# A change to a kernel

A Trainium2 kernel in raw Bass. Each change is traced through the code before it is run; then its result is given, and at the end why.

## The inputs

From the reference program:

~~~python
kernel_name = 'mk_seq_preln_d2_jaxref_r4_e1b466'
~~~

The reference program's inputs, by name, type and shape:

~~~text
L0_attn_x: float32 [1, 2048, 512]
L0_attn_W_xproj: float32 [96, 512]
L0_attn_W_dt: float32 [512, 64]
L0_attn_b_dt: float32 [512]
L0_attn_A_log: float32 [512, 16]
L0_attn_D_param: float32 [512]
L0_ffn_SU_ug: float32 [512]
L0_ffn_SU_dp: float32 [2048]
L0_ffn_Wscale_ug: float32 [4096]
L0_ffn_Wscale_dp: float32 [512]
L0_ffn_W_up: float32 [2048, 512]
L0_ffn_W_gate: float32 [2048, 512]
L0_ffn_W_down: float32 [512, 2048]
L1_attn_W_in: float32 [2048, 512]
L1_attn_conv_w: float32 [1024, 1024]
L1_attn_W_x: float32 [160, 1024]
L1_attn_W_dt: float32 [1024, 128]
L1_attn_b_dt: float32 [1024]
L1_attn_D: float32 [1024]
L1_attn_W_out: float32 [512, 1024]
L1_ffn_gate_w: float32 [64, 512]
L1_ffn_wg: float32 [64, 512, 192]
L1_ffn_wu: float32 [64, 512, 192]
L1_ffn_wd: float32 [64, 192, 512]
~~~

## The kernel

This version passes the check below. Parts that the changes do not touch are left out, as marked.

~~~python
import numpy as np
T, D = 2048, 512
P = 128
CH = 512
NCH = T // CH
TT = CH // P
KT = D // P
NS = 16
R = 64
F0 = 2048
M0 = F0 // P
HALF = M0 // 2
I1 = 1024
M1 = I1 // P
E, TOPK, CAP, FE = 64, 8, 128, 192
FH = FE // 2
ROW = D + E + 1
# ... lines 18 to 23 stand in the diff
    v = i[:, None] & i[None, :]
    odd = np.zeros((n, n), np.int64)
# ... lines 26 to 28 left out
H4 = hadamard(4).astype(int)
def build(nc, a):
# ... lines 31 to 35 left out
    ds = bass.ds
    top = ExitStack()
    sem = lambda n: top.enter_context(nc.semaphore(n))
    def wait(eng, s, v):
        if not (isinstance(v, int) and v <= 0):
            eng.wait_ge(s, v)
    def sb(ctx, name, shape, dt=fp32):
        return ctx.enter_context(nc.sbuf_tensor(name, shape, dt))
    def chunk(tensor, c):
        return tensor[ds(c * CH, CH), :].rearrange("(t p) d -> p t d", p=P)
    acc = [a["acc0"], a["acc1"]]
    class Norm:
        def __init__(self, n):
            self.bn = sem(n + "_bn")
            self.mv = sem(n + "_mv")
            self.ve = sem(n + "_ve")
            self.rs = sem(n + "_rs")
            self.xn = sem(n + "_xn")
            self.tp = sem(n + "_tp")
            self.xT = sem(n + "_xT")
            self.lo = sem(n + "_lo")
    with top:
        S_const = sem("constants_ready")
# ... lines 59 to 67 left out
        def norm_stats(dve, n, c, src):
# ... lines 69 to 71 left out
            dve.wait_ge(S_const, 1)
# ... lines 73 to 76 left out
        def norm_rstd(pool, n, c):
            pool.wait_ge(S_const, 1)
            pool.wait_ge(n.mv, c + 1)
            nc.gpsimd.tensor_tensor(ve[:, :], mv[:, :, 1], eps[:, :], ALU.add).then_inc(n.ve, 1)
            pool.wait_ge(n.ve, c + 1)
            nc.gpsimd.tensor_tensor(rs[:, :], ve[:, :], neghalf[:, :], ALU.pow).then_inc(n.rs, 1)
        def normalize(n, t, dst, src):
            return nc.vector.tensor_scalar(dst, src[:, t, :], mv[:, t, 0:1], rs[:, t:t + 1],
# ... lines 85 to 92 stand in the diff
            sel = sb(A, "sel", [P, 2 * NS], f32r)
            self32 = sb(A, "self32", [P, 2 * NS])
            vec = sb(A, "vec", [P, 3 * KT + 3 * M0])
            b_dt, dpar, su_ug = vec[:, 0:KT], vec[:, KT:2 * KT], vec[:, 2 * KT:3 * KT]
# ... lines 97 to 100 left out
            cs = sb(A, "cs", [P, M0])
            state = sb(A, "state", [P, KT, NS])
            xin = sb(A, "xin", [P, TT, D])
# ... lines 104 to 107 left out
            dA = [sb(A, f"dA{i}", [P, KT, CH]) for i in range(2)]
            bx = [sb(A, f"bx{i}", [P, KT, CH]) for i in range(2)]
            dtr = xnt[0:R, 0, :]
# ... lines 111 to 127 stand in the diff
            S_sp = sem("sp_sum"); S_dl = sem("delta_ready"); S_u = sem("u_ready"); S_yi = sem("y_init")
            S_bb = sem("b_bcast"); S_cb = sem("c_bcast"); S_dA = sem("dA_ready"); S_bm = sem("bx_made")
# ... lines 130 to 159 stand in the diff
                                     (an[:, :, :], a["A_log"].rearrange("(k p) n -> p k n", p=P)),
                                     (had[:, :, :], a["had"].rearrange("p (s q) -> p s q", s=2)),
# ... lines 162 to 187 stand in the diff
                        pe.wait_ge(n.xn, 4 * c + t + 1)
# ... lines 189 to 212 stand in the diff
                        nc.tensor.matmul(PB[n % 2][:, :], sel[:, n:n + 1].to_broadcast([P, P]), xdr[:, :],
                                         start=True, stop=True).then_inc(S_bb, 1)
# ... lines 215 to 220 stand in the diff
                        for t in range(TT):
                            for k in range(KT):
                                last = nc.tensor.transpose(PF[t][:, k * P:(k + 1) * P], y[:, k, t * P:(t + 1) * P], ident[:, :])
                            last.then_inc(S_yT, 1)
                        for t in range(TT):
                            transposes(n2, c, t, HB[t])
# ... lines 227 to 282 stand in the diff
                    def evac(n, c, t, b, dst):
# ... lines 284 to 306 stand in the diff
                        last.then_inc(S_yi, 1)
                    def decay(c, n):
                        wait(act, S_sc, NS * c + n - 1)
                        for k in range(KT):
                            last = nc.scalar.activation(dA[n % 2][:, k, :], dl[:, k, :], ACT.Exp, scale=an[:, k, n:n + 1])
# ... lines 312 to 355 stand in the diff
                        head(c, f)
                        act.wait_ge(S_dl, c + 1)
# ... lines 358 to 365 stand in the diff
                    def norm(n, c, src):
                        norm_stats(dve, n, c, src)
                        dve.wait_ge(n.rs, c + 1)
                        for t in range(TT):
# ... lines 370 to 401 stand in the diff
                        if n == 0:
                            dve.wait_ge(S_u, c + 1)
                        nc.vector.tensor_tensor(b[:, :, :], u[:, :, :], PB[n % 2][:, :].unsqueeze(1).to_broadcast([P, KT, CH]),
                                                ALU.mult).then_inc(S_bm, 1)
                        dve.wait_ge(S_dA, i + 1)
                        dve.wait_ge(S_bm, i + 1)
                        for k in range(KT):
# ... lines 409 to 415 stand in the diff
                        dve.wait_ge(S_sv, i + 1)
                        nc.vector.tensor_tensor(b[:, :, :], b[:, :, :], PC[n % 2][:, :].unsqueeze(1).to_broadcast([P, KT, CH]),
                                                ALU.mult).then_inc(S_cm, 1)
                    def tail(c):
                        wait(dve, S_x2, 16 * c)
                        for t in range(TT):
                            dve.wait_ge(S_yT, 4 * c + t + 1)
                            nc.vector.tensor_tensor(x1[:, t, :], xin[:, t, :], PF[t][:, :], ALU.add).then_inc(S_x1, 1)
# ... lines 424 to 429 stand in the diff
                            dve.wait_ge(S_th, M0 * c + j + 1)
                            nc.vector.scalar_tensor_tensor(out=th[:, j % 2, :], in0=th[:, j % 2, :], scalar=1.0, in1=g[:, :],
# ... lines 432 to 447 stand in the diff
                    dve.wait_ge(S_w, 16 * 9)
                    dve.wait_ge(S_an, 1)
                    nc.vector.tensor_scalar(an[:, :, :], an[:, :, :], -1.0, None, ALU.mult).then_inc(S_an, 1)
                    nc.vector.tensor_scalar(gsh[:, :], wsg, 0.5 / D ** 0.5, None, ALU.mult).then_inc(S_cs, 1)
                    nc.vector.tensor_tensor(cs[:, :], wsg, wsu, ALU.mult).then_inc(S_cs, 1)
                    dve.wait_ge(S_cs, 2)
                    nc.vector.tensor_tensor(cs[:, :], cs[:, :], su_dp, ALU.mult).then_inc(S_cs, 1)
# ... lines 455 to 473 stand in the diff
                    def add(c, n):
                        i = NS * c + n
                        pool.wait_ge(S_cm, i + 1)
                        wait(pool, S_ya, i)
# ... lines 478 to 511 stand in the diff
            wz = sb(B, "wz", [P, 2, KT, I1], f32r)
            wo = sb(B, "wo", [P, 2, M1, D], f32r)
# ... lines 514 to 516 left out
            before = sb(B, "before", [P, P], bf16)
# ... lines 518 to 525 left out
            xT = sb(B, "xT", [P, 2, KT, CH], f32r)
# ... lines 527 to 538 left out
            S_w = sem("b_weights"); S_big = [sem("b_big0"), sem("b_big1")]; S_sm = sem("b_small")
            S_fm = sem("fold_mm"); S_fh = sem("fold_hi"); S_fl = sem("fold_lo"); S_wh = sem("weight_hi"); S_wl = sem("weight_lo")
            S_xb = sem("xb_in"); S_xr = sem("xr_in"); S_zm = sem("z_mm"); S_xm = sem("xc_mm"); S_tz = sem("z_tanh")
# ... lines 542 to 553 left out
            with nc.Block() as block:
# ... lines 555 to 664 left out
                def _(act):
                    def split_hi(c, t):
                        act.wait_ge(n3.tp, 4 * c + t + 1)
                        nc.scalar.activation(xT[:, 0, :, t * P:(t + 1) * P], BT[t % 2][:, :].rearrange("p (k q) -> p k q", k=KT),
                                             ACT.Copy).then_inc(n3.xT, 1)
# ... lines 670 to 709 left out
                def _(dve):
# ... lines 711 to 718 left out
                    def split_lo(c, t):
                        dve.wait_ge(n3.xT, 4 * c + t + 1)
                        hi = xT[:, 0, :, t * P:(t + 1) * P]
                        nc.vector.tensor_tensor(xT[:, 1, :, t * P:(t + 1) * P], BT[t % 2][:, :].rearrange("p (k q) -> p k q", k=KT),
                                                hi.bitcast(fp32), ALU.subtract).then_inc(n3.lo, 1)
# ... lines 724 to 861 left out
        C = ExitStack()
        with C:
# ... lines 864 to 872 left out
            tok = sb(C, "tok", [P, SLOTS], u32)
# ... lines 874 to 880 left out
            with nc.Block() as block:
# ... lines 882 to 900 left out
                def _(sp):
                    def load(q, i):
                        e = SLOTS * q + i
                        first = isinstance(q, int) and q == 0
# ... lines 905 to 917 left out
                def _(pe):
# ... lines 919 to 941 left out
                    def down(q, i):
# ... lines 943 to 962 left out
                def _(act):
# ... lines 964 to 973 left out
                    def down(q, i):
# ... lines 975 to 990 left out
                def _(dve):
                    def gated(q, i):
# ... lines 993 to 1026 left out
        with Dd:
# ... lines 1028 to 1031 left out
            with nc.Block() as block:
                @block.sync
                def _(sp):
                    for c in range(NCH):
                        sp.dma_start(pa[:, c], chunk(acc[0], c)).then_inc(S_ab[c], 16)
                        sp.dma_start(pb_[:, c], chunk(acc[1], c)).then_inc(S_ab[c], 16)
                    for c in range(NCH):
                        sp.wait_ge(S_s, c + 1)
                        sp.dma_start(chunk(a["out"][0], c), pa[:, c]).then_inc(S_out, 16)
                    sp.wait_ge(S_out, 16 * NCH)
                @block.vector
                def _(dve):
                    for c in range(NCH):
                        dve.wait_ge(S_ab[c], 32)
                        nc.vector.tensor_tensor(pa[:, c], pa[:, c], pb_[:, c], ALU.add).then_inc(S_s, 1)
def arrange(i):
# ... lines 1048 to 1064 left out
    m["ident"] = np.eye(P, dtype=np.float32)
    m["had"] = np.concatenate([h, -h], 1)
# ... lines 1067 to 1072 stand in the diff
    import concourse.bacc as bacc
    from concourse import mybir
    from concourse.bass_utils import run_bass_kernel_spmd
# ... lines 1076 to 1082 stand in the diff
    r = run_bass_kernel_spmd(nc, [{k + "_in": v for k, v in arrays.items()}], core_ids=[0])
    return r.results[0]["out"]
~~~

## The check

Each version is built for the chip and then run in the instruction-level simulator with its race detector on. The run must end, and the outputs must be finite and agree with the reference within bounds. A version can fail by a data race, a semaphore race, a deadlock, NaN or inf, wrong values, a read of memory that it has not written, or a refusal by the build. The simulator fills memory that was never written with NaN and refuses most reads of bytes that still belong to an earlier tile.

## Change 1, to the kernel above

~~~diff
--- before.py
+++ after.py
@@ -18,6 +18,7 @@
 NROWS = T + P
 FAR = 1.0e6
 EPS = 1e-5
+RING = 3
 SLOTS = 4
 def hadamard(n):
     i = np.arange(n)
@@ -85,8 +86,8 @@
                                            ALU.subtract, ALU.mult).then_inc(n.xn, 1)
         A = ExitStack()
         with A:
-            wug = sb(A, "wug", [P, KT, 2 * F0])
-            wdn = sb(A, "wdn", [P, M0, D])
+            wug = sb(A, "wug", [P, KT, 2 * F0], f32r)
+            ring = sb(A, "ring", [P, RING, 2 * D], f32r)
             had = sb(A, "had", [P, 2, P])
             wxp = sb(A, "wxp", [P, KT, P])
             wdt = sb(A, "wdt", [R, D])
@@ -111,17 +112,26 @@
             xdr = sb(A, "xdr", [P, CH], f32r)
             x1 = sb(A, "x1", [P, TT, D])
             wsdp = x1[:, TT - 1, :]
-            xn2T = sb(A, "xn2T", [P, KT, CH])
-            act8 = sb(A, "act8", [P, HALF, CH])
             th = sb(A, "th", [P, 2, CH])
-            raw = [act8[:, 4 * i:4 * i + 4, :] for i in range(2)]
+            with ExitStack() as prep_only:
+                raw_u = sb(prep_only, "raw_u", [P, 2, 4, 512])
+                raw_d = sb(prep_only, "raw_d", [P, 2, M0 * P])
+                staged = sb(prep_only, "staged", [P, 8, 512], f32r)
+            raw = [raw_u[:, i, :, :] for i in range(2)]
+            rawd, sums = raw_d[:, 0, :], raw_d[:, 1, :]
+            stage_u = [staged[:, i, :] for i in range(4)]
+            stage_d = [[staged[:, 4 + 2 * i + part, :] for part in range(2)] for i in range(2)]
+            xn2T = sb(A, "xn2T", [P, 2, KT, CH], f32r)
+            act8 = sb(A, "act8", [P, 2, HALF, CH], f32r)
             PB, PC, PF = bank[0:2], bank[2:4], bank[4:8]
             HB = [bank[0], bank[1], bank[2], bank[3]]
             n1, n2 = Norm("n1"), Norm("n2")
             S_x = sem("x_in"); S_w = sem("weights_in")
-            S_raw = [sem("raw_in0"), sem("raw_in1")]
-            S_wsc = sem("raw_scaled"); S_pmm = sem("prep_mm"); S_pev = sem("prep_ev")
-            S_bf = sem("butterfly"); S_bc = sem("butterfly_copied"); S_sel = sem("selectors")
+            S_raw = [sem("raw_in0"), sem("raw_in1")]; S_rawd = sem("raw_down_in")
+            S_wsc = sem("raw_scaled"); S_pmm = sem("prep_mm"); S_ph = sem("prep_hi"); S_pl = sem("prep_lo")
+            S_bf = sem("butterfly"); S_sel = sem("selectors")
+            S_su = [sem(f"up_stored{i}") for i in range(4)]; S_sd = [sem(f"down_stored{i}") for i in range(2)]
+            S_ring = [sem(f"ring_in{i}") for i in range(RING)]; S_dk = sem("down_block_used")
             S_an = sem("decay_rates"); S_cs = sem("scales_ready"); S_st0 = sem("state_zeroed")
             S_xd = sem("xdbl_mm"); S_hi = sem("xdbl_hi"); S_h2 = sem("xdbl_split"); S_dt = sem("dt_mm")
             S_abs = sem("sp_abs"); S_exp = sem("sp_exp"); S_ln = sem("sp_ln"); S_rel = sem("sp_relu")
@@ -130,30 +140,68 @@
             S_sc = sem("scanned"); S_sv = sem("state_saved"); S_cm = sem("h_weighted"); S_ya = sem("y_added")
             S_yT = sem("y_transposed"); S_x1 = sem("x1_made")
             S_g = sem("gate_mm"); S_up = sem("up_mm"); S_th = sem("tanh_done"); S_hg = sem("half_gated")
-            S_gt = sem("gated"); S_dm = sem("down_mm"); S_de = sem("down_added"); S_x2 = sem("x2_stored")
-            S_fill = sem("slots_filled"); S_z = sem("fill_tile")
-            fill = th[:, :, :].rearrange("p a b -> p (a b)")[:, 0:ROW]
-            ffn_steps = [("up", j) for j in range(HALF)] + [("down", 0)] + \
-                        [("up", j) for j in range(HALF, M0)] + [("down", 1)]
-            ffn_slots = [[s] for s in ffn_steps[:4]] + [[s] for s in ffn_steps[4:]] + [[], []]
-            GROUPS = 12
+            S_gt = sem("gated"); S_ah = sem("gated_hi"); S_al = sem("gated_lo")
+            S_dm = sem("down_mm"); S_de = sem("down_added"); S_x2 = sem("x2_stored")
+            S_fill = sem("slots_filled")
+            ups = lambda h: [[("up", HALF * h + j)] for j in range(HALF)]
+            downs = lambda h: [[("down", 4 * h + q), ("down", 4 * h + q + 1)] for q in (0, 2)]
+            ffn_slots = ups(0) + downs(0) + ups(1) + downs(1)
+            NSLOT = len(ffn_slots)
+            serves = [("up", j) for j in range(HALF)] + [("down", k) for k in range(HALF)] + \
+                     [("up", j) for j in range(HALF, M0)] + [("down", k) for k in range(HALF, M0)]
+            LOADS = len(serves)
+            per_chunk = [len(range(r, LOADS, RING)) for r in range(RING)]
+            load_of = {w: s for s, w in enumerate(serves)}
+            def ring_ready(pe, c, what):
+                s = load_of[what]
+                r = s % RING
+                pe.wait_ge(S_ring[r], 16 * (per_chunk[r] * c + s // RING + 1))
+                return ring[:, r, :]
+            kinds = ["u", "u", "d"] * 4
+            number_of = [kinds[:i].count(kinds[i]) for i in range(len(kinds))]
+            prep_slots = {2: 0} | {4 + n: n + 1 for n in range(len(kinds) - 1)}
             with nc.Block() as block:
                 @block.sync
                 def _(sp):
-                    def load_x(c):
-                        wait(sp, S_x1, 4 * c)
-                        sp.dma_start(xin[:, :, :], chunk(a["x"][0], c)).then_inc(S_x, 16)
-                    def raw_group(g):
-                        if g >= 2:
-                            sp.wait_ge(S_pmm, 4 * (g - 1))
-                        if g < 4:
-                            src = a["wdT"].rearrange("(m p) h -> p m h", p=P)[:, 4 * g:4 * g + 4, :]
+                    def load_raw(kind, g):
+                        if kind == "d":
+                            src = a["wdT"].rearrange("(m p) h -> p m h", p=P)[:, :, P * g:P * g + P]
+                            sp.dma_start(rawd.rearrange("p (m h) -> p m h", m=M0), src).then_inc(S_rawd, 16)
                         else:
-                            w = a["wgT"] if g < 8 else a["wuT"]
-                            b = g % 4
-                            src = w.rearrange("(k p) i -> p k i", p=P)[:, :, 512 * b:512 * b + 512]
-                        sp.dma_start(raw[g % 2], src).then_inc(S_raw[g % 2], 16)
-                    load_x(0)
+                            src = a["wgT" if g < 4 else "wuT"].rearrange("(k p) i -> p k i", p=P)[:, :, 512 * (g % 4):512 * (g % 4) + 512]
+                            sp.dma_start(raw[g % 2], src).then_inc(S_raw[g % 2], 16)
+                    def store_prep(i):
+                        g = number_of[i]
+                        for m in range(4):
+                            sp.wait_ge(S_pl, 4 * i + m + 1)
+                            if kinds[i] == "u":
+                                b = g % 4
+                                dst = a["w_up"].rearrange("(b j) p k w c -> b w k p j c", b=4)[b, g // 4, m]
+                                sp.dma_start(dst, stage_u[m].rearrange("p (j c) -> p j c", j=4).bitcast(fp32)).then_inc(S_su[m], 16)
+                            else:
+                                for part in range(2):
+                                    dst = a["w_down"].rearrange("(x m) p s (g c) -> m s g p x c", x=4, g=4)[m, part, g]
+                                    sp.dma_start(dst, stage_d[m % 2][part].rearrange("p (x c) -> p x c", x=4).bitcast(fp32)).then_inc(S_sd[m % 2], 16)
+                    def fill_slots(e, n):
+                        sp.dma_start(a["slots"][ds(e * P, n * P), :].rearrange("(e p) c -> p e c", p=P),
+                                     a["empty"].unsqueeze(1).to_broadcast([P, n, ROW])).then_inc(S_fill, 16)
+                    def zero_rows(c):
+                        sp.dma_start(chunk(acc[1], c), a["empty"][:, 0:D].unsqueeze(1).to_broadcast([P, TT, D])).then_inc(S_fill, 16)
+                    def load_ring(c, s, first=False):
+                        r = s % RING
+                        if not first:
+                            kind, j = serves[s - RING if s >= RING else max(range(r, LOADS, RING))]
+                            b = c if s >= RING else c - 1
+                            if kind == "up":
+                                sp.wait_ge(S_up, M0 * b + j + 1)
+                            elif j % HALF == HALF - 1:
+                                sp.wait_ge(S_dm, 8 * b + 4 * (j // HALF) + 4)
+                            else:
+                                sp.wait_ge(S_dk, 2 * (HALF - 1) * b + (HALF - 1) * (j // HALF) + j % HALF + 1)
+                        kind, j = serves[s]
+                        src = a["w_up"][j].rearrange("p k w c -> p (k w c)") if kind == "up" else a["w_down"][j].rearrange("p s h -> p (s h)")
+                        sp.dma_start(ring[:, r, :].bitcast(fp32), src).then_inc(S_ring[r], 16)
+                    sp.dma_start(xin[:, :, :], chunk(a["x"][0], 0)).then_inc(S_x, 16)
                     for dst, src in ((ident[:, :], a["ident"]), (wxp[:, :, 0:96], a["wxpT"].rearrange("(k p) e -> p k e", p=P)),
                                      (wxp[:, :, 96:P], a["wxpT"][:, 64:96].rearrange("(k p) e -> p k e", p=P)),
                                      (wdt[:, :], a["wdtT"]), (vec[:, :], a["vec"]),
@@ -162,26 +210,47 @@
                                      (self32[:, :], a["sel"]),
                                      (wsdp, a["ws_dp"].unsqueeze(0).to_broadcast([P, D]))):
                         sp.dma_start(dst, src).then_inc(S_w, 16)
-                    for g in range(GROUPS):
-                        raw_group(g)
-                    sp.wait_ge(S_z, 2)
-                    sp.dma_start(a["slots"].rearrange("(e p) c -> p e c", p=P),
-                                 fill.unsqueeze(1).to_broadcast([P, E, ROW])).then_inc(S_fill, 16)
+                    load_raw("u", 0); load_raw("d", 0); load_raw("u", 1)
                     for v in acc:
-                        sp.dma_start(v[T:NROWS, :], fill[:, 0:D]).then_inc(S_fill, 16)
-                    sp.dma_start(acc[1][0:T, :].rearrange("(t p) d -> p t d", p=P),
-                                 fill[:, 0:D].unsqueeze(1).to_broadcast([P, NCH * TT, D])).then_inc(S_fill, 16)
-                    load_x(1)
-                    with sp.Fori(1, NCH - 1) as c:
+                        sp.dma_start(v[T:NROWS, :], a["empty"][:, 0:D]).then_inc(S_fill, 16)
+                    for i, kind in enumerate(kinds):
+                        store_prep(i)
+                        g = number_of[i] + (2 if kind == "u" else 1)
+                        if g < kinds.count(kind):
+                            sp.wait_ge(S_pmm, 4 * i + 4)
+                            load_raw(kind, g)
+                    for s in S_su:
+                        sp.wait_ge(s, 16 * 8)
+                    for s in S_sd:
+                        sp.wait_ge(s, 16 * 16)
+                    for s in range(RING):
+                        load_ring(0, s, first=True)
+                    fill_slots(0, E // 4)
+                    zero_rows(0)
+                    sp.wait_ge(S_x1, 4)
+                    sp.dma_start(xin[:, :, :], chunk(a["x"][0], 1)).then_inc(S_x, 16)
+                    def iteration(c, following):
+                        for s in range(RING, LOADS):
+                            load_ring(c - 1, s)
+                            if s in (4, 7, 18, 21):
+                                fill_slots(c * (E // 4) + 4 * (4, 7, 18, 21).index(s), 4)
+                        zero_rows(c)
                         sp.wait_ge(S_de, 8 * c)
                         sp.dma_start(chunk(a["x2"], c - 1), x1[:, :, :]).then_inc(S_x2, 16)
-                        sp.wait_ge(S_x1, 4 * c + 4)
-                        sp.dma_start(xin[:, :, :], chunk(a["x"][0], c + 1)).then_inc(S_x, 16)
-                    for c in (NCH - 2, NCH - 1):
-                        sp.wait_ge(S_de, 8 * (c + 1))
-                        sp.dma_start(chunk(a["x2"], c), x1[:, :, :]).then_inc(S_x2, 16)
+                        for s in range(RING):
+                            load_ring(c, s)
+                        if following:
+                            sp.wait_ge(S_x1, 4 * c + 4)
+                            sp.dma_start(xin[:, :, :], chunk(a["x"][0], c + 1)).then_inc(S_x, 16)
+                    with sp.Fori(1, NCH - 1) as c:
+                        iteration(c, True)
+                    iteration(NCH - 1, False)
+                    for s in range(RING, LOADS):
+                        load_ring(NCH - 1, s)
+                    sp.wait_ge(S_de, 8 * NCH)
+                    sp.dma_start(chunk(a["x2"], NCH - 1), x1[:, :, :]).then_inc(S_x2, 16)
                     sp.wait_ge(S_x2, 16 * NCH)
-                    sp.wait_ge(S_fill, 64)
+                    sp.wait_ge(S_fill, 16 * (2 + 1 + 4 * (NCH - 1) + NCH))
                 @block.tensor
                 def _(pe):
                     def transposes(n, c, t, b):
@@ -189,24 +258,24 @@
                         for k in range(KT):
                             last = nc.tensor.transpose(b[:, k * P:(k + 1) * P], xnt[:, t % 2, k * P:(k + 1) * P], ident[:, :])
                         last.then_inc(n.tp, 1)
-                    def head(c, ffn):
+                    def head(c, side):
                         wait(pe, S_bm, NS * c)
                         wait(pe, S_cm, NS * c)
-                        wait(pe, n2.xT, 4 * c)
+                        wait(pe, n2.lo, 4 * c)
                         for t in range(TT):
                             transposes(n1, c, t, HB[t])
-                        ffn(0)
+                        side(0)
                         pe.wait_ge(n1.xT, 4 * c + 4)
                         for k in range(KT):
                             last = nc.tensor.matmul(HB[0][:, :], wxp[:, k, :], y[:, k, :], start=(k == 0), stop=(k == KT - 1))
                         last.then_inc(S_xd, 1)
-                        ffn(1)
+                        side(1)
                         pe.wait_ge(S_h2, c + 1)
                         for k in range(KT):
                             nc.tensor.matmul(HB[(k + 1) % 4][:, :], wdt[:, k * P:(k + 1) * P], dtr,
                                              start=True, stop=True).then_inc(S_dt, 1)
-                        ffn(2)
-                        ffn(3)
+                        side(2)
+                        side(3)
                         pe.wait_ge(S_rel, 4 * c + 4)
                     def bcast(c, n):
                         wait(pe, S_bm, NS * c + n - 1 if n >= 2 else 0)
@@ -215,6 +284,12 @@
                         wait(pe, S_cm, NS * c + n - 1 if n >= 2 else 0)
                         nc.tensor.matmul(PC[n % 2][:, :], sel[:, NS + n:NS + n + 1].to_broadcast([P, P]), xdr[:, :],
                                          start=True, stop=True).then_inc(S_cb, 1)
+                    def states(c, side):
+                        bcast(c, 0)
+                        for n in range(NS):
+                            if n + 1 < NS:
+                                bcast(c, n + 1)
+                            side(4 + n)
                     def tail(c):
                         wait(pe, S_de, 8 * c)
                         pe.wait_ge(S_ya, NS * (c + 1))
@@ -227,56 +302,67 @@
                     def ffn_step(c, kind, j):
                         if kind == "up":
                             if j == 0:
-                                pe.wait_ge(n2.xT, 4 * c + 4)
+                                pe.wait_ge(n2.lo, 4 * c + 4)
                             if j == HALF:
                                 pe.wait_ge(S_de, 8 * c + 4)
                             if j % HALF >= 2:
                                 pe.wait_ge(S_gt, M0 * c + j - 1)
+                            lo = ring_ready(pe, c, (kind, j)).rearrange("p (k w q) -> p k w q", k=KT, w=2)
                             for which, s in ((0, S_g), (1, S_up)):
                                 b = PF[2 * (j % 2) + which]
+                                w0 = which * F0 + j * P
                                 for k in range(KT):
-                                    w0 = which * F0 + j * P
-                                    last = nc.tensor.matmul(b[:, :], wug[:, k, w0:w0 + P], xn2T[:, k, :],
-                                                            start=(k == 0), stop=(k == KT - 1))
+                                    nc.tensor.matmul(b[:, :], wug[:, k, w0:w0 + P], xn2T[:, 0, k, :], start=(k == 0), stop=False)
+                                    nc.tensor.matmul(b[:, :], wug[:, k, w0:w0 + P], xn2T[:, 1, k, :], start=False, stop=False)
+                                    last = nc.tensor.matmul(b[:, :], lo[:, k, which, :], xn2T[:, 0, k, :], start=False, stop=(k == KT - 1))
                                 last.then_inc(s, 1)
                         else:
-                            pe.wait_ge(S_gt, M0 * c + HALF * (j + 1))
-                            for t in range(TT):
-                                for k in range(HALF):
-                                    last = nc.tensor.matmul(PF[t][:, :], act8[:, k, t * P:(t + 1) * P], wdn[:, HALF * j + k, :],
-                                                            start=(k == 0), stop=(k == HALF - 1))
-                                last.then_inc(S_dm, 1)
+                            half, k0 = j // 4, 2 * (j % 4)
+                            if k0 == 0:
+                                pe.wait_ge(S_gt, M0 * c + HALF * (half + 1))
+                            pe.wait_ge(S_al, M0 * c + HALF * half + k0 + 2)
+                            for k in (k0, k0 + 1):
+                                w = ring_ready(pe, c, ("down", HALF * half + k)).rearrange("p (s h) -> p s h", s=2)
+                                for t in range(TT):
+                                    tok = slice(t * P, (t + 1) * P)
+                                    nc.tensor.matmul(PF[t][:, :], act8[:, 0, k, tok], w[:, 0, :], start=(k == 0), stop=False)
+                                    nc.tensor.matmul(PF[t][:, :], act8[:, 0, k, tok], w[:, 1, :], start=False, stop=False)
+                                    last = nc.tensor.matmul(PF[t][:, :], act8[:, 1, k, tok], w[:, 0, :], start=False, stop=(k == HALF - 1))
+                                    if k == HALF - 1:
+                                        last.then_inc(S_dm, 1)
+                                if k < HALF - 1:
+                                    last.then_inc(S_dk, 1)
                     def ffn(c):
                         return lambda slot: [ffn_step(c, *s) for s in ffn_slots[slot]]
-                    def prep(g):
-                        pe.wait_ge(S_raw[g % 2], 16 * (g // 2 + 1))
-                        if g < 4:
-                            pe.wait_ge(S_wsc, g + 1)
+                    def prep(slot):
+                        if slot not in prep_slots:
+                            return
+                        i = prep_slots[slot]
+                        g = number_of[i]
+                        if kinds[i] == "u":
+                            pe.wait_ge(S_raw[g % 2], 16 * (g // 2 + 1))
+                        else:
+                            pe.wait_ge(S_bf, 4 * g + 4)
                         for m in range(4):
-                            wait(pe, S_pev, 4 * (g - 1) + m + 1 if g else 0)
+                            wait(pe, S_pl, 4 * (i - 1) + m + 1 if i else 0)
                             for k in range(4):
-                                last = nc.tensor.matmul(PF[m][:, :], had[:, 0 if H4[m][k] > 0 else 1, :], raw[g % 2][:, k, :],
+                                x = raw[g % 2][:, k, :] if kinds[i] == "u" else \
+                                    rawd.rearrange("p (x m h) -> p x m h", x=4, m=4)[:, :, k, :]
+                                last = nc.tensor.matmul(PF[m][:, :], had[:, 0 if H4[m][k] > 0 else 1, :], x,
                                                         start=(k == 0), stop=(k == 3))
                             last.then_inc(S_pmm, 1)
                     pe.wait_ge(S_w, 16 * 9)
                     pe.wait_ge(S_sel, 1)
-                    head(0, lambda slot: None)
-                    for n in range(NS):
-                        bcast(0, n)
-                        if n < GROUPS:
-                            prep(n)
-                    pe.wait_ge(S_pev, 4 * GROUPS)
-                    pe.wait_ge(S_bf, 8)
-                    pe.wait_ge(S_bc, 4)
+                    head(0, prep)
+                    states(0, prep)
+                    pe.wait_ge(S_pl, 4 * len(kinds))
                     tail(0)
                     with pe.Fori(1, NCH) as c:
                         f = ffn(c - 1)
                         head(c, f)
-                        for n in range(NS):
-                            bcast(c, n)
-                            f(4 + n)
+                        states(c, f)
                         tail(c)
-                    for slot in range(len(ffn_slots)):
+                    for slot in range(NSLOT):
                         ffn(NCH - 1)(slot)
                 @block.scalar
                 def _(act):
@@ -284,23 +370,23 @@
                         act.wait_ge(n.tp, 4 * c + t + 1)
                         nc.scalar.activation(dst[:, :, t * P:(t + 1) * P], b[:, :].rearrange("p (k q) -> p k q", k=KT),
                                              ACT.Copy).then_inc(n.xT, 1)
-                    def head(c, ffn):
+                    def head(c, side):
                         for t in range(TT):
                             evac(n1, c, t, HB[t], y)
-                        ffn(0)
+                        side(0)
                         act.wait_ge(S_xd, c + 1)
                         nc.scalar.activation(dtr, HB[0][0:R, :], ACT.Copy)
                         nc.scalar.activation(xdr[:, :], HB[0][:, :], ACT.Copy).then_inc(S_hi, 1)
-                        ffn(1)
+                        side(1)
                         for k in range(KT):
                             act.wait_ge(S_dt, 4 * c + k + 1)
                             nc.scalar.activation(dl[:, k, :], HB[(k + 1) % 4][:, :], ACT.Abs, bias=b_dt[:, k:k + 1]).then_inc(S_abs, 1)
                         act.wait_ge(S_abs, 4 * c + 4)
                         nc.scalar.activation(dl[:, :, :], dl[:, :, :], ACT.Exp, scale=-1.0).then_inc(S_exp, 1)
-                        ffn(2)
+                        side(2)
                         act.wait_ge(S_exp, c + 1)
                         nc.scalar.activation(u[:, :, :], dl[:, :, :], ACT.Ln, bias=1.0).then_inc(S_ln, 1)
-                        ffn(3)
+                        side(3)
                         act.wait_ge(S_u, c + 1)
                         for k in range(KT):
                             last = nc.scalar.activation(y[:, k, :], y[:, k, :], ACT.Copy, scale=dpar[:, k:k + 1])
@@ -312,44 +398,46 @@
                         last.then_inc(S_dA, 1)
                     def tail(c):
                         for t in range(TT):
-                            evac(n2, c, t, HB[t], xn2T)
+                            evac(n2, c, t, HB[t], xn2T[:, 0, :, :])
                     def ffn_step(c, kind, j):
                         if kind == "up":
                             act.wait_ge(S_g, M0 * c + j + 1)
                             if j >= 2:
-                                act.wait_ge(S_gt, M0 * c + j - 1)
+                                act.wait_ge(S_al, M0 * c + j - 1)
                             nc.scalar.activation(th[:, j % 2, :], PF[2 * (j % 2)][:, :], ACT.Tanh, scale=gsh[:, j:j + 1]).then_inc(S_th, 1)
+                    def split_hi(c, kind, j):
+                        if kind == "up":
+                            act.wait_ge(S_gt, M0 * c + j + 1)
+                            nc.scalar.activation(act8[:, 0, j % HALF, :], th[:, j % 2, :], ACT.Copy).then_inc(S_ah, 1)
                     def ffn(c):
-                        return lambda slot: [ffn_step(c, *s) for s in ffn_slots[slot]]
-                    def prep(g):
+                        def f(slot):
+                            for s in ffn_slots[slot - 1] if slot >= 1 else ():
+                                ffn_step(c, *s)
+                                split_hi(c, *s)
+                        return f
+                    def prep(slot):
+                        if slot - 1 not in prep_slots:
+                            return
+                        i = prep_slots[slot - 1]
+                        g = number_of[i]
                         for m in range(4):
-                            act.wait_ge(S_pmm, 4 * g + m + 1)
-                            if g < 4:
-                                nc.scalar.activation(wdn[:, 4 * g + m, :], PF[m][:, :], ACT.Copy).then_inc(S_pev, 1)
+                            act.wait_ge(S_pmm, 4 * i + m + 1)
+                            if kinds[i] == "u":
+                                nc.scalar.activation(wug[:, m, 512 * g:512 * g + 512], PF[m][:, :], ACT.Copy,
+                                                     scale=su_ug[:, m:m + 1]).then_inc(S_ph, 1)
                             else:
-                                b = g - 4
-                                nc.scalar.activation(wug[:, m, 512 * b:512 * b + 512], PF[m][:, :], ACT.Copy,
-                                                     scale=su_ug[:, m:m + 1]).then_inc(S_pev, 1)
-                    def butterfly_copy(i):
-                        lo = (0, 2, 0, 1)[i]
-                        act.wait_ge(S_bf, 2 * i + 2)
-                        nc.scalar.activation(wdn[:, 4 * lo:4 * lo + 4, :], (x1, xn2T)[i % 2][:, :, :], ACT.Copy).then_inc(S_bc, 1)
+                                wait(act, S_sd[m % 2], 32 * (2 * g + m // 2))
+                                nc.scalar.activation(stage_d[m % 2][0], PF[m][:, :], ACT.Copy).then_inc(S_ph, 1)
                     act.wait_ge(S_w, 16 * 9)
                     nc.scalar.activation(an[:, :, :], an[:, :, :], ACT.Exp).then_inc(S_an, 1)
                     nc.scalar.activation(sel[:, :], self32[:, :], ACT.Copy).then_inc(S_sel, 1)
-                    head(0, lambda slot: None)
+                    head(0, prep)
                     act.wait_ge(S_an, 2)
+                    act.wait_ge(S_dl, 1)
                     for n in range(NS):
-                        if n == 0:
-                            act.wait_ge(S_dl, 1)
                         decay(0, n)
-                        if n < GROUPS:
-                            prep(n)
-                        if n >= 10 and n % 2 == 0:
-                            butterfly_copy((n - 10) // 2)
-                    butterfly_copy(3)
+                        prep(4 + n)
                     act.wait_ge(S_cs, 4)
-                    act.wait_ge(S_fill, 64)
                     tail(0)
                     with act.Fori(1, NCH) as c:
                         f = ffn(c - 1)
@@ -358,8 +446,9 @@
                         for n in range(NS):
                             decay(c, n)
                             f(4 + n)
+                        f(NSLOT)
                         tail(c)
-                    for slot in range(len(ffn_slots)):
+                    for slot in range(NSLOT + 1):
                         ffn(NCH - 1)(slot)
                 @block.vector
                 def _(dve):
@@ -370,32 +459,32 @@
                             if t >= 2:
                                 dve.wait_ge(n.tp, 4 * c + t - 1)
                             normalize(n, t, xnt[:, t % 2, :], src)
-                    def head(c, ffn):
+                    def head(c, side):
                         dve.wait_ge(S_x, 16 * (c + 1))
                         wait(dve, n2.tp, 4 * c)
                         norm(n1, c, xin)
-                        ffn(0)
+                        side(0)
                         dve.wait_ge(S_hi, c + 1)
                         nc.vector.tensor_tensor(xdr[96:P, :], HB[0][96:P, :], xdr[96:P, :].bitcast(fp32), ALU.subtract).then_inc(S_h2, 1)
-                        ffn(1)
+                        side(1)
                         wait(dve, S_ya, NS * c)
                         for k in range(KT):
                             dve.wait_ge(S_abs, 4 * c + k + 1)
                             nc.vector.tensor_scalar(bx[0][:, k, :], HB[(k + 1) % 4][:, :], b_dt[:, k:k + 1], 0.0, ALU.add, ALU.max).then_inc(S_rel, 1)
-                        ffn(2)
+                        side(2)
                         dve.wait_ge(S_exp, c + 1)
                         nc.vector.tensor_scalar(bx[1][:, :, :], dl[:, :, :], 1.0, 1.0, ALU.add, ALU.subtract).then_inc(S_sp, 1)
                         dve.wait_ge(S_sp, 3 * c + 1)
                         nc.vector.tensor_tensor(bx[1][:, :, :], dl[:, :, :], bx[1][:, :, :], ALU.subtract).then_inc(S_sp, 1)
                         dve.wait_ge(S_sp, 3 * c + 2)
                         nc.vector.tensor_tensor(bx[1][:, :, :], bx[1][:, :, :], bx[0][:, :, :], ALU.add).then_inc(S_sp, 1)
-                        ffn(3)
+                        side(3)
                         dve.wait_ge(S_ln, c + 1)
                         dve.wait_ge(S_sp, 3 * c + 3)
                         nc.vector.tensor_tensor(dl[:, :, :], u[:, :, :], bx[1][:, :, :], ALU.add).then_inc(S_dl, 1)
                         dve.wait_ge(S_dl, c + 1)
                         nc.vector.tensor_tensor(u[:, :, :], dl[:, :, :], y[:, :, :], ALU.mult).then_inc(S_u, 1)
-                    def scan(c, n, ffn):
+                    def scan(c, n, side):
                         b, i = bx[n % 2], NS * c + n
                         dve.wait_ge(S_bb, i + 1)
                         wait(dve, S_ya, i - 1)
@@ -409,7 +498,7 @@
                             last = nc.vector.tensor_tensor_scan(b[:, k, :], dA[n % 2][:, k, :], b[:, k, :], state[:, k, n:n + 1],
                                                                 ALU.mult, ALU.add)
                         last.then_inc(S_sc, 1)
-                        ffn(4 + n)
+                        side(4 + n)
                         dve.wait_ge(S_sc, i + 1)
                         nc.vector.tensor_copy(state[:, :, n:n + 1], b[:, :, CH - 1:CH]).then_inc(S_sv, 1)
                         dve.wait_ge(S_cb, i + 1)
@@ -424,6 +513,11 @@
                         dve.wait_ge(S_x1, 4 * c + 4)
                         dve.wait_ge(n1.tp, 4 * c + 4)
                         norm(n2, c, x1)
+                        for t in range(TT):
+                            dve.wait_ge(n2.xT, 4 * c + t + 1)
+                            tok = slice(t * P, (t + 1) * P)
+                            nc.vector.tensor_tensor(xn2T[:, 1, :, tok], HB[t][:, :].rearrange("p (k q) -> p k q", k=KT),
+                                                    xn2T[:, 0, :, tok].bitcast(fp32), ALU.subtract).then_inc(n2.lo, 1)
                     def ffn_step(c, kind, j):
                         if kind == "up":
                             g, up = PF[2 * (j % 2)], PF[2 * (j % 2) + 1]
@@ -432,16 +526,33 @@
                                                            op0=ALU.add, op1=ALU.mult).then_inc(S_hg, 1)
                             dve.wait_ge(S_up, M0 * c + j + 1)
                             dve.wait_ge(S_hg, M0 * c + j + 1)
-                            nc.vector.scalar_tensor_tensor(out=act8[:, j % HALF, :], in0=up[:, :], scalar=cs[:, j:j + 1],
+                            nc.vector.scalar_tensor_tensor(out=th[:, j % 2, :], in0=up[:, :], scalar=cs[:, j:j + 1],
                                                            in1=th[:, j % 2, :], op0=ALU.mult, op1=ALU.mult).then_inc(S_gt, 1)
-                        else:
+                        elif j % 4 == 3:
+                            half = j // 4
                             for t in range(TT):
-                                dve.wait_ge(S_dm, 8 * c + 4 * j + t + 1)
-                                if j == 1:
+                                dve.wait_ge(S_dm, 8 * c + 4 * half + t + 1)
+                                if half == 1:
                                     dve.wait_ge(S_de, 8 * c + t + 1)
                                 nc.vector.tensor_tensor(x1[:, t, :], x1[:, t, :], PF[t][:, :], ALU.add).then_inc(S_de, 1)
                     def ffn(c):
-                        return lambda slot: [ffn_step(c, *s) for s in ffn_slots[slot]]
+                        return lambda slot: [ffn_step(c, *s) for s in (ffn_slots[slot - 1] if slot >= 1 else ())]
+                    def prep(slot):
+                        if slot - 2 not in prep_slots:
+                            return
+                        i = prep_slots[slot - 2]
+                        g = number_of[i]
+                        for m in range(4):
+                            dve.wait_ge(S_ph, 4 * i + m + 1)
+                            if kinds[i] == "u":
+                                wait(dve, S_su[m], 16 * g)
+                                nc.vector.scalar_tensor_tensor(out=stage_u[m], in0=PF[m][:, :], scalar=su_ug[:, m:m + 1],
+                                                               in1=wug[:, m, 512 * g:512 * g + 512].bitcast(fp32),
+                                                               op0=ALU.mult, op1=ALU.subtract).then_inc(S_pl, 1)
+                            else:
+                                wait(dve, S_sd[m % 2], 32 * (2 * g + m // 2))
+                                nc.vector.tensor_tensor(stage_d[m % 2][1], PF[m][:, :], stage_d[m % 2][0].bitcast(fp32),
+                                                        ALU.subtract).then_inc(S_pl, 1)
                     nc.vector.memset(state[:, :, :], 0.0).then_inc(S_st0, 1)
                     nc.vector.memset(eps[:, :], EPS)
                     nc.vector.memset(neghalf[:, :], -0.5).then_inc(S_const, 1)
@@ -455,19 +566,18 @@
                     dve.wait_ge(S_cs, 3)
                     nc.vector.tensor_scalar(cs[:, :], cs[:, :], 0.5 / (D * F0 ** 0.5), None, ALU.mult).then_inc(S_cs, 1)
                     dve.wait_ge(S_st0, 1)
-                    nc.vector.memset(fill[:, 0:ROW - 1], 0.0).then_inc(S_z, 1)
                     head(0, lambda slot: None)
                     for n in range(NS):
-                        scan(0, n, lambda slot: None)
-                    dve.wait_ge(S_bc, 4)
+                        scan(0, n, prep)
                     tail(0)
                     with dve.Fori(1, NCH) as c:
                         f = ffn(c - 1)
                         head(c, f)
                         for n in range(NS):
                             scan(c, n, f)
+                        f(NSLOT)
                         tail(c)
-                    for slot in range(len(ffn_slots)):
+                    for slot in range(NSLOT + 1):
                         ffn(NCH - 1)(slot)
                 @block.gpsimd
                 def _(pool):
@@ -478,34 +588,49 @@
                         if n == 0:
                             pool.wait_ge(S_yi, c + 1)
                         nc.gpsimd.tensor_tensor(y[:, :, :], y[:, :, :], bx[n % 2][:, :, :], ALU.add).then_inc(S_ya, 1)
-                    def butterfly(i, second):
-                        lo, hi = ((0, 1), (2, 3), (0, 2), (1, 3))[i]
-                        p, q = wdn[:, 4 * lo:4 * lo + 4, :], wdn[:, 4 * hi:4 * hi + 4, :]
-                        if not second:
-                            pool.wait_ge(S_pev, 16)
-                            wait(pool, S_bc, i)
-                            wait(pool, S_bf, 2 * i)
-                            nc.gpsimd.tensor_tensor((x1, xn2T)[i % 2][:, :, :], p, q, ALU.add).then_inc(S_bf, 1)
+                    def split_lo(c, slot):
+                        for kind, j in ffn_slots[slot - 1] if slot >= 1 else ():
+                            if kind == "up":
+                                pool.wait_ge(S_const, 1)
+                                pool.wait_ge(S_ah, M0 * c + j + 1)
+                                nc.gpsimd.tensor_tensor(act8[:, 1, j % HALF, :], th[:, j % 2, :], act8[:, 0, j % HALF, :].bitcast(fp32),
+                                                        ALU.subtract).then_inc(S_al, 1)
+                    def butterfly(g, part):
+                        p, q = (rawd, sums) if part == 1 else (sums, rawd)
+                        if part == 0:
+                            pool.wait_ge(S_rawd, 16 * (g + 1))
+                            v = rawd.rearrange("p (m h) -> p m h", m=M0)
+                            nc.gpsimd.tensor_tensor(v, v, wsdp[:, g * P:(g + 1) * P].unsqueeze(1).to_broadcast([P, M0, P]), ALU.mult).then_inc(S_wsc, 1)
+                            return
+                        if part == 1:
+                            pool.wait_ge(S_wsc, g + 1)
+                            pool.wait_ge(S_bf, 4 * g) if g else None
                         else:
-                            pool.wait_ge(S_bf, 2 * i + 1)
-                            nc.gpsimd.tensor_tensor(q, p, q, ALU.subtract).then_inc(S_bf, 1)
+                            pool.wait_ge(S_bf, 4 * g + 2)
+                        shape = "p (a b c) -> p a b c" if part == 1 else "p (b a c) -> p a b c"
+                        pv, qv = (v.rearrange(shape, a=2, b=2) for v in (p, q))
+                        for i, op in enumerate((ALU.add, ALU.subtract)):
+                            nc.gpsimd.tensor_tensor(qv[:, :, i, :], pv[:, :, 0, :], pv[:, :, 1, :], op).then_inc(S_bf, 1)
                     pool.wait_ge(S_w, 16 * 9)
-                    nc.gpsimd.iota(fill[:, ROW - 1:ROW], [[0, 1]], base=T, channel_multiplier=1,
-                                   allow_small_or_imprecise_dtypes=True).then_inc(S_z, 1)
                     norm_rstd(pool, n1, 0)
-                    for g in range(4):
-                        pool.wait_ge(S_raw[g % 2], 16 * (g // 2 + 1))
-                        nc.gpsimd.tensor_tensor(raw[g % 2], raw[g % 2], wsdp.unsqueeze(1).to_broadcast([P, 4, D]), ALU.mult).then_inc(S_wsc, 1)
+                    for part in range(3):
+                        butterfly(0, part)
                     for n in range(NS):
                         add(0, n)
-                        if n >= 8:
-                            butterfly((n - 8) // 2, n % 2 == 1)
+                        if 2 <= n < 11:
+                            butterfly((n + 1) // 3, (n + 1) % 3)
                     norm_rstd(pool, n2, 0)
                     with pool.Fori(1, NCH) as c:
                         norm_rstd(pool, n1, c)
+                        for slot in range(4):
+                            split_lo(c - 1, slot)
                         for n in range(NS):
+                            split_lo(c - 1, 4 + n)
                             add(c, n)
+                        split_lo(c - 1, NSLOT)
                         norm_rstd(pool, n2, c)
+                    for slot in range(NSLOT + 1):
+                        split_lo(NCH - 1, slot)
         B = ExitStack()
         with B:
             wx = sb(B, "wx", [P, 2, KT, I1], f32r)
@@ -1067,6 +1192,7 @@
     m["sel"] = sel
     m["before"] = np.triu(np.ones((P, P), np.float32), 1)
     m["first_slot"] = np.broadcast_to((np.arange(E) * P + 1).astype(np.float32), (P, E))
+    m["empty"] = np.concatenate([np.zeros((P, D + E), np.float32), (T + np.arange(P, dtype=np.float32)).reshape(P, 1)], 1)
     m["number"] = np.arange(P, dtype=np.float32).reshape(P, 1)
     return {k: np.ascontiguousarray(v) for k, v in m.items()}
 def kernel(**inputs):
@@ -1076,7 +1202,8 @@
     nc = bacc.Bacc("TRN2", target_bir_lowering=False, num_devices=1, dynamic_dma_scratch_size=8192)
     arrays = arrange(inputs)
     a = {k: nc.dram_tensor(k + "_in", v.shape, mybir.dt.from_np(v.dtype), kind="ExternalInput").ap() for k, v in arrays.items()}
-    for name, shape in (("x2", (T, D)), ("acc0", (NROWS, D)), ("acc1", (NROWS, D)), ("slots", (E * P, ROW))):
+    for name, shape in (("x2", (T, D)), ("acc0", (NROWS, D)), ("acc1", (NROWS, D)), ("slots", (E * P, ROW)),
+                        ("w_up", (M0, P, KT, 2, P)), ("w_down", (M0, P, 2, D))):
         a[name] = nc.dram_tensor(name, shape, mybir.dt.float32, kind="Internal").ap()
     a["out"] = nc.dram_tensor("out", (1, T, D), mybir.dt.float32, kind="ExternalOutput").ap()
     build(nc, a)
~~~

### Trace

1. Hunks in order.
- `RING = 3` is new.
- `wug` becomes f32r, and `wdn` gives way to `ring` (12 KiB per partition).
- `xn2T` and `act8` become two-part f32r tiles laid over a scoped `raw_u`, `raw_d`, `staged`. New semaphores are S_rawd, S_ph, S_pl, S_su, S_sd, S_ring, S_dk, S_ah, S_al. `ffn_slots` is rebuilt, and new tables are `serves`, `per_chunk`, `load_of`, `kinds`, `number_of`, `prep_slots`.
- SP gets new raw loads, `store_prep`, fills from `a["empty"]`, and ring loads.
- PE gets `states`, three-product matmuls, and `prep` by slot on PF (banks 4 to 7).
- ACT gets `split_hi`, and `prep` one slot later.
- DVE gets a subtraction for xn2T's low part, and `prep` two slots later.
- Pool gets `split_lo` and three-part butterflies.
- The host adds `empty`, `w_up` and `w_down`.

2. Overlay and space. `raw_u` is 2*4*512*4 = 16 KiB, `raw_d` 2*2048*4 = 16 KiB, `staged` 8*512*4 = 16 KiB. `xn2T` is 16 KiB and `act8` 32 KiB, so the 48 KiB match. The old set wug 64 + wdn 32 + xn2T 8 + act8 16 = 120 KiB becomes 64 + 12 + 48 = 124 KiB. The growth is 4 KiB and the total cannot be formed from the printed lines.
Could `act8` be written while a store still reads `staged`? The low part is written after S_ah, which follows S_gt, S_up and `ring_ready`. The ring is loaded only after `sp.wait_ge(s, 16 * 8)` and `sp.wait_ge(s, 16 * 16)`. That closes it.

3. Store counts. There are eight "u" items, and each adds 16 to every S_su[m], giving 128 = 16*8. There are four "d" items, each with m = 0..3 and two parts, so S_sd[m % 2] gains 64 per item and ends at 256 = 16*16. The counts agree.

4. Butterfly. Part 0 scales `rawd` (S_wsc). Part 1 writes `sums` and raises S_bf by 2. Part 2 writes `rawd` and raises it by 2 more, after a wait on 4g + 2. PE waits on 4g + 4. Column blocks are 512 = 4*128, so the butterflies act on x and PE's H4 on m. The store view `(x m) p s (g c)` uses the same order. For g = 0 all three parts run before Pool's state loop, so S_bf reaches 4 without the scan.

5. Slot map, by hand. `prep_slots` is {2:0, 4:1, 5:2, 6:3, ..., 14:11}, and `kinds` begins u, u, d.
- PE calls `side(slot)` with the slot itself: item 0 at slot 2, item 1 at slot 4 (n = 0), item 2 at slot 5 (n = 1).
- ACT uses `slot - 1`: item 0 at slot 3 in `head`, item 1 at slot 5 (n = 1), item 2 at slot 6 (n = 2).
- DVE uses `slot - 2`: item 0 at slot 4 (n = 0), item 1 at slot 6 (n = 2), item 2 at slot 7 (n = 3).
Each engine covers all twelve items; DVE's last is slot 16 (n = 12).

6. Items 0 and 1 ("u"). PE fills PF[m], and ACT copies into `wug` and raises S_ph. `wait(dve, S_su[m], 16 * g)` is skipped at g = 0, and at g = 1 it needs the store of item 0. ACT has no store wait on this kind. In scan(0,0) DVE needs S_dA >= 1 from decay(0,0), then raises S_pl to 4. In scan(0,2) it needs S_dA >= 3; ACT reaches decay(0,2) after prep(5), which needs only S_pmm up to 8. PE gave those at slot 4 after S_pl 1 to 4. S_pl then reaches 8 and both items finish.

7. Item 2 ("d", g = 0) on PE. At n = 1 PE issues bcast(0,2), then waits S_bf >= 4 and S_pl >= 5..8, which step 6 supplies. S_pmm reaches 12, and the load is covered by the early `load_raw("d", 0)`.

8. Item 2 on ACT. ACT runs decay(0,2), then prep(6), before decay(0,3). For each m it executes `wait(act, S_sd[m % 2], 32 * (2 * g + m // 2))`. With g = 0, m = 0 and m = 1 have value 0, so no wait is issued; S_ph reaches 9 and 10. At m = 2 the wait is S_sd[0] >= 32. Who raises it? Only SP's `store_prep(2)` at m = 0: two DMAs of 16 after `sp.wait_ge(S_pl, 4 * i + m + 1)`, that is S_pl >= 9.

9. Who brings S_pl to 9? Only DVE's prep of item 2, at slot 7, inside scan(0,3). Could that run while ACT stands at m = 2? In `scan` the order is the multiply into b, then `dve.wait_ge(S_dA, i + 1)`, the scans, then `side(4 + n)`. For n = 3 the wait is S_dA >= 4. S_dA gains 1 per `decay`, so after decay(0,2) it is 3. The fourth comes from decay(0,3), which stands behind prep(6) on ACT.

10. The cycle is therefore: ACT at m = 2 needs S_sd[0] = 32; SP needs S_pl = 9; DVE's slot 7 needs S_dA = 4; ACT's decay(0,3) needs m = 2 to pass. Can an increment from elsewhere open it? S_sd is raised only in the "d" branch of `store_prep`, and no earlier item is "d". S_pl stands at 8 after items 0 and 1. The printed sites of S_dA are the one in `decay` and the one wait. An instruction waiting at the head of ACT's queue holds the later decay: the Trainium skill's PSUM page says the ScalarE and VectorE queues are strict FIFO. The cycle does not depend on timing.

11. Could Pool be stuck earlier or free it? Pool after add(0,2) enters butterfly(1,0) and waits S_rawd >= 32, which SP loads after store_prep(2). It joins the stall and cannot raise S_pl, S_sd or S_dA.

12. Faults before that point. PF banks are overwritten only after S_pl of the former item, which follows both the ACT read and the DVE read of the same bank. `raw[0]` is reloaded after S_pmm 4. DVE reads `wug` after S_ph. `wsdp` arrives under S_w, on which Pool waits. No race is found on this path.

13. Build legality, briefly. Pool touches only SBUF in `butterfly` and `split_lo`. DVE's new instructions take one PSUM input each. The f32r tiles in DMAs (`ring`, `staged`) are bitcast to fp32, so that both sides are fp32. No refusal shows in the printed lines.

14. Later parts. `ring_ready` uses 16 * (per_chunk[r] * c + s // RING + 1) with loads in `serves` order, 32 in all, so per_chunk is 11, 11, 10. Fills total 16 * (2 + 1 + 12 + 4), matching two tail rows, sixteen-expert pieces and four zero chunks. These are not reached.

15. Weighing. The only fault found is the ACT, SP, DVE cycle on the first "d" item: two `stage_d` buffers serve four m values, while DVE's half of the work sits one state behind ACT's. It is met on every schedule in chunk 0. The forecast is a run that stops with ACT waiting on S_sd[0], SP on S_pl and DVE on S_dA.

Verdict before the run: it deadlocks (chance of passing: 3 in 100).

### Result

The version deadlocked.

~~~text
DeadlockException: Deadlock detected!
simulate(): machine quiescent with 42 timeline(s) still parked — deadlock:
  core 0 I-2581: parked on SemWait { wait: SyncWait { sync_type: semaphore, id: 132, ant_name: Some("down_stored0"), wait_mode: sem_ge_imm, wait_value: Some(32), wait_reg: None }, receive_overhead_ns: 8 }
  core 0 I-3222: parked on SemWait { wait: SyncWait { sync_type: semaphore, id: 155, ant_name: Some("dA_ready"), wait_mode: sem_ge_imm, wait_value: Some(4), wait_reg: None }, receive_overhead_ns: 11 }
  core 0 I-4200: parked on SemWait { wait: SyncWait { sync_type: semaphore, id: 121, ant_name: Some("raw_down_in"), wait_mode: sem_ge_imm, wait_value: Some(32), wait_reg: None }, receive_overhead_ns: 35 }
  core 0 I-661: parked on SemWait { wait: SyncWait { sync_type: semaphore, id: 125, ant_name: Some("prep_lo"), wait_mode: sem_ge_imm, wait_value: Some(9), wait_reg: None }, receive_overhead_ns: 29 }
[cut]
~~~

## Trying a fix

Steps 8 to 10 found this fault. The parked `down_stored0` at 32 is ACT in prep(6), `dA_ready` at 4 is DVE in scan(0,3), and `prep_lo` at 9 is SP. A repair must put decay(0,3) ahead of ACT's half of item 2.

~~~diff
--- before.py
+++ after.py
@@ -417,7 +417,7 @@
                         return f
                     def prep(slot):
-                        if slot - 1 not in prep_slots:
+                        if slot - 2 not in prep_slots:
                             return
-                        i = prep_slots[slot - 1]
+                        i = prep_slots[slot - 2]
                         g = number_of[i]
                         for m in range(4):
~~~

ACT now handles each item in the state where DVE does, item 2 at n = 3 after decay(0,3), so S_dA is 4 before the S_sd wait. All twelve items still fit, the last at n = 12. PE issues bcast(0,n+1) before its own prep, so later S_pl and S_bf waits stay satisfiable by hand. The risk is the FFN, ring and overlay code that the deadlock hid; its counts agree on paper. Chance of passing: 77 in 100.

The patched version passed the check.

The run confirms that the deadlock is gone and that the check passes; the patched version was not run on a chip. The patch cures the cycle and gives up ACT's one-state lead over DVE. "A repair must put decay(0,3) ahead" is false: DVE's half could instead move to `slot - 1`, inside `scan(0, 2)`, if `head(0, lambda slot: None)` also took `prep` for item 0, which would fall at slot 3. That alternative is traced by hand.

## Why change 1 failed

The rule that decides is in the code: each increment stands behind the wait that it must release, over in-order queues. A chip would hang too, since these waits cannot be met there either.

Before the change nothing of the kind could close. ACT's `prep` waited only on S_pmm and copied straight into `wdn` or `wug`; it had no staging buffer to wait for, and DVE had no part in the prep items.

The trace in hindsight. The forecast was right, and steps 8 to 11 decided it. Step 14 is false in "sixteen-expert pieces": `fill_slots(0, E // 4)` is one piece of 16, and the other twelve have 4 each. "two tail rows" is false as well: `v[T:NROWS, :]` is a block of 128 rows in each of two tensors. Its total, 2 + 1 + 12 + 4 = 19, stands. Its closing "These are not reached" is false for those two blocks: SP issues both before the `store_prep` loop in which it stops. Step 2 left the space total open; since the run began, the build took the kernel, which settles that and step 13. The pass of the patched version bears out that the later parts held no second fault that the check finds.

To carry over. When a change splits a double-buffered producer and its consumer over two engines at different offsets in a state loop, check whether the producer's buffer wait must be released by a consumer step that needs a later state of the producer's own queue.
